# Routing hand-over at the end of the first phase: row buffers and completion counts of the last two scatter pairs, placement of the late table work, and order of the first-tile gathers

A Trainium2 kernel in raw Bass, reviewed for correctness before it was run.

## The reference

~~~python
import numpy as np
import jax
import jax.numpy as jnp
def _softmax(x, axis=-1):
    return jax.nn.softmax(x, axis=axis)
def _gelu(x):
    return jax.nn.gelu(x, approximate=True)
def _silu(x):
    return jax.nn.silu(x)
def _sigmoid(x):
    return jax.nn.sigmoid(x)
def _layernorm(x, axis=-1, eps=1e-05):
    m = jnp.mean(x, axis=axis, keepdims=True)
    v = jnp.var(x, axis=axis, keepdims=True)
    return (x - m) / jnp.sqrt(v + eps)
def _scatter_add(tgt, idx, src, axis=0):
    return tgt.at[idx].add(src)
def _segment_sum(src, seg, n):
    return jax.ops.segment_sum(src, seg, n)
kernel_name = 'mk_adaln_d1_jaxref_r4_f8030c'
def setup_inputs(seed: int=0):
    np.random.seed(seed)
    _w = jnp.asarray
    def _L0_attn_setup():
        import jax, jax.numpy as jnp
        import numpy as np
        BATCH, SEQ, D_MODEL, D_STATE = (4, 1024, 512, 256)
        key = jax.random.key(seed)
        kx, kb, kc = jax.random.split(key, 3)
        x = jax.random.normal(kx, (BATCH, SEQ, D_MODEL), dtype=jnp.float32)
        B = jax.random.normal(kb, (D_STATE, D_MODEL), dtype=jnp.float32) * 0.01
        C = jax.random.normal(kc, (D_MODEL, D_STATE), dtype=jnp.float32) * 0.01
        D = jnp.zeros((D_MODEL,), dtype=jnp.float32)
        return {'x': x, 'B': B, 'C': C, 'D': D}
    _L0_attn_in = _L0_attn_setup()
    def _L0_ffn_setup():
        import jax, jax.numpy as jnp
        import numpy as np
        E = 8
        K = 2
        DIM = 512
        INTER = 352
        N_SHARED = 2
        STD = 0.02
        key = jax.random.key(seed)
        ks = jax.random.split(key, 9)
        B, S = (2, 512)
        return {'x': jax.random.normal(ks[0], (B, S, DIM), dtype=jnp.float32), 'gate_w': jax.random.normal(ks[1], (E, DIM), dtype=jnp.float32) * STD, 'router_bias': jnp.zeros((E,), dtype=jnp.float32), 'W1': jax.random.normal(ks[2], (E, DIM, INTER), dtype=jnp.float32) * STD, 'W3': jax.random.normal(ks[3], (E, DIM, INTER), dtype=jnp.float32) * STD, 'W2': jax.random.normal(ks[4], (E, INTER, DIM), dtype=jnp.float32) * STD, 'sw1': jax.random.normal(ks[5], (N_SHARED * INTER, DIM), dtype=jnp.float32) * STD, 'sw3': jax.random.normal(ks[6], (N_SHARED * INTER, DIM), dtype=jnp.float32) * STD, 'sw2': jax.random.normal(ks[7], (DIM, N_SHARED * INTER), dtype=jnp.float32) * STD}
    _L0_ffn_in = _L0_ffn_setup()
    _L0_c = _w((lambda *s: np.random.randn(*s).astype(np.float32) * 0.05)(1, 512))
    _L0_wmod = _w((lambda *s: np.random.randn(*s).astype(np.float32) * 0.05)(512, 6 * 512) * 512 ** (-0.5))
    _d = {'L0_attn_x': _L0_attn_in['x'], 'L0_attn_B': _L0_attn_in['B'], 'L0_attn_C': _L0_attn_in['C'], 'L0_attn_D': _L0_attn_in['D'], 'L0_ffn_gate_w': _L0_ffn_in['gate_w'], 'L0_ffn_router_bias': _L0_ffn_in['router_bias'], 'L0_ffn_W1': _L0_ffn_in['W1'], 'L0_ffn_W3': _L0_ffn_in['W3'], 'L0_ffn_W2': _L0_ffn_in['W2'], 'L0_ffn_sw1': _L0_ffn_in['sw1'], 'L0_ffn_sw3': _L0_ffn_in['sw3'], 'L0_ffn_sw2': _L0_ffn_in['sw2'], 'L0_c': _L0_c, 'L0_wmod': _L0_wmod}
    _x0 = _d['L0_attn_x']
    _d['L0_attn_x'] = jax.random.normal(jax.random.fold_in(jax.random.key(seed), 1), (1, 2048, 512), dtype=_x0.dtype)
    del _x0
    return _d
def reference(L0_attn_x, L0_attn_B, L0_attn_C, L0_attn_D, L0_ffn_gate_w, L0_ffn_router_bias, L0_ffn_W1, L0_ffn_W3, L0_ffn_W2, L0_ffn_sw1, L0_ffn_sw3, L0_ffn_sw2, L0_c, L0_wmod):
    def _L0_attn_ref(x, B, C, D):
        import jax, jax.numpy as jnp
        import numpy as np
        BATCH, SEQ, D_MODEL, D_STATE = (4, 1024, 512, 256)
        state = jnp.tanh(jnp.einsum('bsd,nd->bsn', x, B))
        return jnp.einsum('bsn,dn->bsd', state, C) + D * x
    def _L0_ffn_ref(x, gate_w, router_bias, W1, W3, W2, sw1, sw3, sw2):
        import jax, jax.numpy as jnp
        import numpy as np
        E = 8
        K = 2
        DIM = 512
        INTER = 352
        N_SHARED = 2
        STD = 0.02
        B, S, D = x.shape
        X = x.reshape(-1, D)
        T = X.shape[0]
        logits = jnp.einsum('td,ed->te', X, gate_w)
        scores = jax.nn.sigmoid(logits)
        sel = scores + router_bias[None, :]
        _, idx = jax.lax.top_k(sel, K)
        w = jnp.take_along_axis(scores, idx, axis=1)
        w = w / jnp.clip(jnp.sum(w, axis=-1, keepdims=True), 1e-12)
        gate_full = jnp.zeros((T, E), dtype=w.dtype).at[jnp.arange(T)[:, None], idx].set(w)
        h1 = jnp.einsum('td,edh->eth', X, W1)
        h3 = jnp.einsum('td,edh->eth', X, W3)
        y = jnp.einsum('eth,ehd->etd', jax.nn.silu(h1) * h3, W2)
        out = jnp.einsum('etd,te->td', y, gate_full)
        shared = jnp.einsum('th,dh->td', jax.nn.silu(jnp.einsum('td,hd->th', X, sw1)) * jnp.einsum('td,hd->th', X, sw3), sw2)
        out = out + shared
        return out.reshape(B, S, D)
    x = L0_attn_x
    mod = (_silu(L0_c) @ L0_wmod).reshape(L0_c.shape[0], 6, 1, -1)
    sa, ca, ga, sb, cb, gb = (mod[:, 0], mod[:, 1], mod[:, 2], mod[:, 3], mod[:, 4], mod[:, 5])
    ga = (2 * (ga >= 0) - 1) * jnp.maximum(jnp.abs(ga), 0.25)
    gb = (2 * (gb >= 0) - 1) * jnp.maximum(jnp.abs(gb), 0.25)
    h = _layernorm(x, axis=-1) * (1 + ca) + sa
    x = x + ga * _L0_attn_ref(h, L0_attn_B, L0_attn_C, L0_attn_D)
    h = _layernorm(x, axis=-1) * (1 + cb) + sb
    x = x + gb * _L0_ffn_ref(h, L0_ffn_gate_w, L0_ffn_router_bias, L0_ffn_W1, L0_ffn_W3, L0_ffn_W2, L0_ffn_sw1, L0_ffn_sw3, L0_ffn_sw2)
    return x
_drawn_inputs = setup_inputs
def setup_inputs(seed=0):
    import zlib
    import numpy as np
    out = dict(_drawn_inputs(seed))
    spreads = {'L0_attn_D': (0.0, 0.325), 'L0_ffn_router_bias': (0.0, 0.8)}
    factors = {'L0_attn_B': 6.532,
     'L0_attn_C': 6.521,
     'L0_ffn_gate_w': 8.0,
     'L0_ffn_W1': 7.96,
     'L0_ffn_W3': 7.806,
     'L0_ffn_W2': 7.794,
     'L0_ffn_sw1': 3.999,
     'L0_ffn_sw3': 3.911,
     'L0_ffn_sw2': 3.904}
    for name, (base, spread) in spreads.items():
        noise = np.random.default_rng([zlib.crc32(name.encode()), seed]).standard_normal(out[name].shape)
        drawn = base * np.exp(spread * noise) if base else spread * noise
        out[name] = jnp.asarray(drawn.astype(out[name].dtype))
    for name, factor in factors.items():
        out[name] = (out[name] * factor).astype(out[name].dtype)
    return out
~~~

## The kernel before

This version passed the check below.

Parts that the change does not touch are left out, as marked.

~~~python
from contextlib import ExitStack
import concourse.bass as bass
from concourse import mybir
F32 = mybir.dt.float32
F32R = mybir.dt.float32r
BF16 = mybir.dt.bfloat16
I32 = mybir.dt.int32
U32 = mybir.dt.uint32
ALU = mybir.AluOpType
ACT = mybir.ActivationFunctionType
AX = mybir.AxisListType
P = 128
T, D, N, F, E = 2048, 512, 256, 352, 8
KD, KN = D // P, N // P
NT = T // P
NP = NT // 2
KF = -(-F // P)
FP = KF * P
UP = 2 * F
WSZ = KD * UP + KF * D
WDN = KD * UP
PIECES = [(0, WDN // 2), (WDN // 2, WDN), (WDN, WSZ)]
NW = len(PIECES)
SMAX = 2 * T // P + E
SMIN = 2 * T // P
R = T + P
KR, KM, KB = 12, 6, 9
UPA = UP + E
SH = KD * E
SHARED_A, SHARED_B = E + 1, E
CB = 2
NB = 2 * CB
EPS = 1e-5
BIG = 3.0e38
# ... lines 35 to 41 left out
CW = _at
TB_ROW, TB_OFF = 0, SMAX
TB_NEED = TB_OFF + SMAX + 1
TB_ORDER = TB_NEED + SMAX + 1
TB_FIN = TB_ORDER + E + 2
TB_ITERS = TB_FIN + E + 2
TB_JEND = TB_ITERS + 1
TB_PAR = TB_ITERS + 2
TBW = TB_PAR + E + 4
def build(nc, x, ccol, wmod, bt, ct, dvec, gwt, rb, w_all, consts, out):
    hs = nc.dram_tensor("hs_rows", (T, D), F32, kind="Internal").ap()
    xs = nc.dram_tensor("xs_rows", (E * R + P, D), F32, kind="Internal").ap()
    ys = nc.dram_tensor("ys_rows", (SMAX * P, D), F32, kind="Internal").ap()
    with ExitStack() as ctx:
        def sb(name, shape, dt=F32):
            return ctx.enter_context(nc.sbuf_tensor(name, shape, dt))
        def sem(name):
            return ctx.enter_context(nc.semaphore(name))
        bank = [ctx.enter_context(nc.psum_tensor(f"bank{i}", [P, 512], F32)) for i in range(8)]
# ... lines 61 to 147 left out
        hrow = [mods[:, 0:2, :], tmpa[:, :, :]]
        rowb = [raw[:, 2 * t * D:2 * t * D + 2 * D].rearrange("p (k d) -> p k d", k=2) for t in range(NB)]
        btr = xtf[:, :, :].rearrange("p b d -> p (b d)").rearrange("p (k n) -> p k n", k=KD)
        cga = h2
# ... lines 152 to 190 left out
        s_shi = sem("s_shi")
        s_slo = sem("s_slo")
        s_xa, s_xb, s_xd = sem("s_xa"), sem("s_xb"), sem("s_xd")
        s_at = sem("s_at")
        s_x1 = sem("s_x1")
        s_u = sem("s_u")
        s_h2 = sem("s_h2")
        s_nat = sem("s_nat")
        s_h2T = sem("s_h2T")
        s_lg = sem("s_lg")
        s_gwh, s_gwl = sem("s_gwh"), sem("s_gwl")
        s_sc = sem("s_sc")
        s_rt = sem("s_rt")
        s_hrow = [sem("s_hrow"), sem("s_hrow_last")]
        s_w2g = sem("s_w2g")
        s_scat = sem("s_scat")
        s_rank = sem("s_rank")
        s_row, s_tab = sem("s_row"), sem("s_tab")
        s_pad = sem("s_pad")
        w_hi, w_raw, w_ready = [sem(f"w_hi{k}") for k in range(NW)], sem("w_raw"), sem("w_ready")
        q = {}
        for sec in "ASC":
            for n in ("xt", "xhi", "xlo", "up", "silu", "g", "gt", "ghi", "glo", "dn", "y", "idx"):
                q[sec, n] = sem(f"{n}_{sec}")
            q[sec, "xin"] = [sem(f"xin{j}_{sec}") for j in range(2)]
            q[sec, "ydma"] = [sem(f"ydma{j}_{sec}") for j in range(2)]
        s_gath = [sem(f"s_gath{j}") for j in range(2)]
        s_c2, s_c3, s_c4 = sem("s_c2"), sem("s_c3"), sem("s_c4")
        s_by, s_bx, s_bidx = sem("s_by"), sem("s_bx"), sem("s_bidx")
        s_brow = [sem(f"s_brow{t}") for t in range(NB)]
        s_b1, s_b2, s_b3, s_b4, s_bout = (sem(n) for n in ("s_b1", "s_b2", "s_b3", "s_b4", "s_bout"))
        block = ctx.enter_context(nc.Block())
        WM = [1, 0, 2, 4, 3, 5]
        SLOT, LOADED, MBANK = [0, 1, 2, 0, 1, 0], [16, 16, 16, 32, 32, 48], [0, 1, 0, 1, 7, 7]
# ... lines 225 to 232 left out
        def value(eng, v):
            if isinstance(v, int):
                return v
            at[0] += 1
# ... lines 237 to 247 left out
        def h2_bank(lo, j):
            return bank[(6, 4)[j]] if lo > NP else bank[4 + j]
        def live(lag, lo, hi):
            return lo - lag >= 0 and hi - lag < NP
        def routes(lo, hi):
            return lo - 4 >= 0 and hi - 4 < NP
        def steps(eng, step, known, unrolled=False):
            for i in range(CB):
                for j in range(2):
                    step(i, j, None, "B")
            iters = known()
            for i in range(CB, CB + 2):
                for j in range(2):
                    step(i, j, None, "S")
            with eng.Fori(CB + 2, iters + CB) as i:
                for j in range(2):
                    step(i, j, None, "S")
            first = NP - 1 if unrolled else CB + 2
            for c in range(CB, first):
                for j in range(2):
                    step(iters + c, j, c, "C")
            if not unrolled:
                with eng.Fori(first, NP - 1) as c:
                    for j in range(2):
# ... lines 272 to 276 left out
        def _(sp):
# ... lines 278 to 304 left out
            piece(5)
            shared(2)
            sp.dma_start(gw[:, :, :], gwt).then_inc(l_gate, 16)
            sp.dma_start(rbias[:, :], rb.to_broadcast([P, E])).then_inc(l_gate, 16)
            sp.wait_ge(pchain, 3)
            sp.dma_start(ys[SMIN * P:, :].rearrange("(s p) d -> p s d", p=P),
                         zrow[:, :].unsqueeze(1).to_broadcast([P, SMAX - SMIN, D])).then_inc(s_pad, 16)
            sp.dma_start(xs[E * R:, :], zrow[:, :]).then_inc(s_pad, 16)
            sp.dma_start(xs[0:E * R, :].rearrange("(e r) d -> r e d", r=R)[0:P],
                         zrow[:, :].unsqueeze(1).to_broadcast([P, E, D])).then_inc(s_pad, 16)
            sp.wait_ge(s_mod, 6)
            for g in range(2, 4):
                tiles(g)
            def load(src, j, row):
                sp.dma_start(xin[:, j, :], src[bass.ds(row, P), :]).then_inc(q["S", "xin"][j], 16)
            def body(it, lo, hi):
                if lo == NP + 2:
                    sp.wait_ge(s_nat, NP * 16)
                    sp.wait_ge(s_h2T, NP)
                    for t in range(2):
                        load(hs, t, t * P)
                    sp.wait_ge(s_xd, NP)
                    sp.dma_start(hrow[1], hs[(NP - 1) * 2 * P:NP * 2 * P, :].rearrange("(b p) d -> p b d", p=P)
                                 ).then_inc(s_hrow[1], 16)
                if routes(lo, hi):
                    p = it - 4
                    left = value(sp, p * 64)
                    sp.wait_ge(s_nat, p * 16 + 16)
                    if lo > 4:
                        sp.wait_ge(s_scat, left)
                    sp.dma_start(hrow[0], hs[bass.ds(p * 2 * P, 2 * P), :].rearrange("(b p) d -> p b d", p=P)
                                 ).then_inc(s_hrow[0], 16)
                if live(2, lo, hi):
                    p = it - 2
                    sp.wait_ge(s_h2, p * 2 + 2)
                    sp.dma_start(hs[bass.ds(p * 2 * P, 2 * P), :].rearrange("(b p) d -> p b d", p=P),
                                 h2[:, :, :]).then_inc(s_nat, 16)
            sp.wait_ge(s_a12, 3)
            sp.wait_ge(s_colT, 1)
            iterations(sp, body)
            def next_b(s, j):
                row = row_of(s * 2 + (j + 3))
                sp.wait_ge(q["S", "xt"], s * 2 + (j + 2 + NB))
                load(xs, 1 - j, row)
            def next_c(s, j, tile):
                sp.wait_ge(q["S", "xt"], s * 2 + (j + 2 + NB))
                load(hs, 1 - j, tile * P)
            def row_of(n):
                return sp.value_load(ti[0:1, bass.ds(n + TB_ROW, 1)], min_val=0, max_val=E * R)
            def store_y(s, j):
                sp.wait_ge(q["S", "y"], s * 2 + (j + 1))
                sp.dma_start(ys[bass.ds(s * (2 * P) + j * P, P), :], ybuf[:, j, :]).then_inc(q["S", "ydma"][j], 16)
            def store_out(c, j):
                sp.wait_ge(s_c4, (c - CB) * 2 + (j + 1))
                sp.dma_start(out[bass.ds(c * (2 * P) + j * P, P), :], ybuf[:, j, :]).then_inc(q["C", "ydma"][j], 16)
            def store_first(t):
                sp.wait_ge(s_b4, t + 1)
                sp.dma_start(out[t * P:(t + 1) * P, :], rowb[t][:, 1, :]).then_inc(s_bout, 16)
            for t in range(2, NB):
                sp.wait_ge(q["S", "xt"], t - 1)
                load(hs, t % 2, t * P)
            sp.wait_ge(s_pad, 48)
            sp.wait_ge(s_scat, 64 * NP)
            sp.wait_ge(s_row, 1)
            for n in range(3):
                row = row_of(n)
                sp.wait_ge(q["S", "xt"], NB - 1 + n)
                load(xs, n % 2, row)
            sp.wait_ge(s_tab, 1)
            iters = pairs_of_b(sp)
            next_b(0, 0)
            next_b(0, 1)
            store_y(0, 0)
            with sp.Fori(1, iters - 2) as s:
                for j in range(2):
                    next_b(s, j)
                    store_y(s - 1 + j, 1 - j)
            next_b(iters - 2, 0)
            store_y(iters - 3, 1)
            for n in range(-3, 0):
                j = n % 2
                next_c(iters + (n - j) // 2, j, NB + n + 3)
                store_y(iters + (n - j) // 2 - 1 + j, 1 - j)
            for c in range(CB, NP):
                for j in range(2):
                    if 2 * c + j + 3 < NT:
                        next_c(iters + (c - CB), j, 2 * c + j + 3)
                    if c + j == CB:
                        store_y(iters - 1, 1)
                    elif 2 * c + j + 3 < NT:
                        store_out(c - 1 + j, 1 - j)
                    m = (c - CB) * 2 + j - 4
                    if 0 <= m < 2 * NB and m % 2 == 1:
                        store_first(m // 2)
            for c in (NP - 2, NP - 1):
                for j in range(2):
                    store_out(c, j)
            for j in range(2):
                sp.wait_ge(q["C", "ydma"][j], 16 * (NP - CB))
            sp.wait_ge(s_bout, 16 * NB)
        @block.gpsimd
        def _(pool):
# ... lines 407 to 411 left out
            def fetch_raw(row):
                pool.dma_start(raw[:, :], w_all[bass.ds(row * P, P), :]).then_inc(w_raw, 16)
            def fetch(row, off, pieces=range(NW)):
                for k in pieces:
                    a, b = PIECES[k]
                    pool.dma_start(whi[:, bass.ds(off + (SH + a), b - a)], w_all[bass.ds(row * P, P), a:b],
                                   max_dma_last_dim=8192).then_inc(w_hi[k], 16)
            def load(n, row, off, used):
# ... lines 420 to 447 left out
            def with_d(p):
# ... lines 449 to 451 left out
                pool.wait_ge(s_xb, p * 2 + 2)
                xp = x_all[:, bass.ds(p * 2, 2), :]
                pool.tensor_tensor(xp, xp, tmpa[:, :, :], ALU.add).then_inc(s_xd, 1)
            def first_root(it, lo):
# ... lines 456 to 468 left out
            def body(it, lo, hi):
# ... lines 470 to 486 left out
                    with_d(it)
                if lo == hi == 3:
                    pool.wait_ge(w_ready, NW)
                    fetch_raw(SHARED_B)
                    fetch(SHARED_B, WSZ)
                if lo in (NP, NP + 1):
                    pool.wait_ge(s_h2, (lo - 2) * 2 + 2)
                    low(1, WSZ, [[0, 1], [2]][lo - NP])
                if lo == NP + 2:
                    pool.wait_ge(w_ready, 2 * NW)
                    for t in range(2):
                        pool.wait_ge(q["S", "xin"][t], 16)
                    fetch_raw(0)
                def scatter(p, last):
                    landed, known = 16 if last else value(pool, p * 16 + 16), value(pool, p * KR + KR)
                    pool.wait_ge(s_fold, 1)
                    pool.wait_ge(s_hrow[last], landed)
                    pool.wait_ge(s_rt, known)
                    for j in range(2):
                        for k in range(2):
                            pool.indirect_dma_start(
                                xs[:, :], bass.IndirectOffsetOnAxis(ap=idx4[last][:, 2 * j + k:2 * j + k + 1], axis=0),
                                hrow[last][:, j, :], None).then_inc(s_scat, 16)
                if lo == NP + 2:
                    hi_part(0, lambda: pool.wait_ge(q["A", "up"], NT))
                    hi_part(1, lambda: None)
                if routes(lo, hi):
                    scatter(it - 4, 0)
                if lo == NP + 2:
                    scatter(it - 3, 1)
                    hi_part(2, lambda: pool.wait_ge(q["A", "dn"], NT))
            body(0, 0, 0)
            pool.wait_ge(s_t, 2)
            pool.wait_ge(s_modc, 1)
            for j in range(2):
                pool.tensor_tensor(tmpa[:, j, :], tbuf[:, j, :], mods[:, 1, :], ALU.mult).then_inc(s_xa, 1)
            body(1, 1, 1)
            pool.wait_ge(s_xa, 2)
            pool.wait_ge(s_modc, 2)
            for j in range(2):
                pool.tensor_tensor(tmpa[:, j, :], tmpa[:, j, :], mods[:, 0, :], ALU.add).then_inc(s_xb, 1)
            pool.wait_ge(s_ga, 1)
            pool.wait_ge(l_attn, 32)
            pool.tensor_tensor(a12[:, 0, :], dbc, mods[:, 2, :], ALU.mult).then_inc(s_a12, 1)
            pool.wait_ge(s_a12, 1)
# ... lines 532 to 549 left out
            def table(at, low_, high_):
                return pool.value_load(ti[0:1, bass.ds(at, 1)], min_val=low_, max_val=high_)
            def table(at, low_, high_):
                return pool.value_load(ti[0:1, bass.ds(at, 1)], min_val=low_, max_val=high_)
            pool.wait_ge(s_tab, 1)
            low(2, 0)
            jend = table(TB_JEND, 3, E + 2)
            pool.wait_ge(w_ready, 3 * NW)
            load(3, table(TB_ORDER + 1, 0, E), WSZ, NB)
            with pool.Fori(3, jend) as n:
                row = table(n + (TB_ORDER - 1), 0, E)
                fin = table(n + (TB_FIN - 2), NB, SMAX + NB)
                off = table(n + (TB_PAR + 1), 0, WSZ)
                pool.wait_ge(w_ready, (n + 1) * NW)
# ... lines 564 to 570 left out
            def gather(c, j):
# ... lines 572 to 574 left out
                pool.wait_ge(q["C", "idx"], known)
                if not (isinstance(c, int) and c == CB):
                    pool.wait_ge(s_c2, used)
                for k, dst in ((0, tbuf), (1, xtf)):
                    pool.indirect_dma_start(dst[:, j, :], None, ys[:, :],
                                            bass.IndirectOffsetOnAxis(ap=idx[j][k][:, :], axis=0)
                                            ).then_inc(s_gath[j], 16)
            def gather_first(t, k):
                pool.wait_ge(s_bidx, 1)
                pool.indirect_dma_start(rowb[t][:, k, :], None, ys[:, :],
                                        bass.IndirectOffsetOnAxis(ap=idxb[:, 2 * t + k:2 * t + k + 1], axis=0)
                                        ).then_inc(s_brow[t], 16)
            for j in range(2):
                gather(CB, j)
            for c in range(CB + 1, NP):
                for j in range(2):
                    gather(c, j)
                    n = (c - CB - 1) * 2 + j
                    if n < 2 * NB:
                        gather_first(n // 2, n % 2)
        @block.scalar
        def _(act):
            def high(i, j, src):
                act.wait_ge(q["S", "xt"], i * 2 + (j + 1))
                act.activation(xbh[:, j, :], src[:, :], ACT.Copy).then_inc(q["S", "xhi"], 1)
            def high_a(p, lo):
                act.wait_ge(s_h2T, p + 1)
                if lo > 3:
                    act.wait_ge(q["A", "up"], p * 2)
                for j in range(2):
                    act.activation(xah[:, j, :], h2_bank(lo, j)[:, :], ACT.Copy).then_inc(q["A", "xhi"], 1)
            def hidden(p, j, lo):
                n = p * 2 + (j + 1)
                act.wait_ge(q["A", "up"], n)
                if lo > 3 or j:
                    act.wait_ge(q["A", "g"], p * 2 + j)
                act.activation(s1[:, :], bank[2][:, E:E + F], ACT.Silu).then_inc(q["A", "silu"], 1)
                act.activation(lg[:, bass.ds(p * 2 + j, 1), :].rearrange("p a e -> p (a e)"), bank[2][:, 0:E],
                               ACT.Copy).then_inc(s_lg, 1)
                if lo == NP + 1 and j == 1:
# ... lines 615 to 622 left out
            def scores(p):
                act.wait_ge(s_lg, p * 2 + 2)
                act.activation(sc[:, bass.ds(p * 2, 2), :], lg[:, bass.ds(p * 2, 2), :],
                               ACT.Sigmoid).then_inc(s_sc, 1)
            def first_weights(k):
# ... lines 628 to 640 left out
            def normalise(it):
# ... lines 642 to 644 left out
                for j in range(2):
                    xt = x_all[:, bass.ds(it * 2 + j, 1), :].rearrange("p a d -> p (a d)")
                    act.activation(tbuf[:, j, :], xt, ACT.Identity, bias=nm1[:, j:j + 1],
                                   scale=rs1[:, j:j + 1]).then_inc(s_t, 1)
# ... lines 649 to 683 left out
            def modulation(i):
                m = WM[i]
                act.wait_ge(s_mod, i + 1)
                act.activation(mods[:, m, :], bank[MBANK[i]][:, :], ACT.Identity,
                               bias=const("ones")[:, 0:1] if m in (1, 4) else zrow[:, 0:1]).then_inc(s_modc, 1)
            act.wait_ge(pchain, 3)
            def magnitude(i):
                act.wait_ge(s_sign, 1 if i == 2 else 2)
                act.activation(mods[:, WM[i], :], bank[MBANK[i]][:, :], ACT.Abs, scale=2.0).then_inc(s_abs, 1)
            modulation(0)
# ... lines 694 to 699 left out
            act.activation(chi[:, :, :], cga[:, :, :], ACT.Copy).then_inc(s_chi, 1)
            modulation(3)
            first_weights(0)
            turned(1, 2)
            first_weights(1)
            modulation(4)
            normalise(2)
            states(1, 2)
            magnitude(5)
            act.wait_ge(l_gate, 32)
            act.activation(whi_a[:, :, 0:E], gw[:, :, :], ACT.Copy).then_inc(s_gwh, 1)
            iterations(act, body, 3)
            def result(i, j):
                act.wait_ge(q["S", "dn"], i * 2 + (j + 1))
                if isinstance(i, int) and i == CB:
                    act.wait_ge(s_scat, 64 * NP)
                else:
                    act.wait_ge(q["S", "ydma"][j], (i - CB) * 16)
                act.activation(ybuf[:, j, :], bank[5 + j][:, :], ACT.Copy).then_inc(q["S", "y"], 1)
            def step(i, j, c, sec):
                first, last = sec == "B" and i + j == 0, sec == "C" and isinstance(c, int) and c * 2 + j == NT - 1
                early = sec == "B" and i == 0
                def next_high():
                    if not first:
                        act.wait_ge(q["S", "up"], i * 2 + j)
                    high(i + j, 1 - j, bank[j])
                if not last and not early:
                    next_high()
                act.wait_ge(q["S", "up"], i * 2 + (j + 1))
                if first:
                    act.wait_ge(q["A", "g"], NT)
                else:
                    act.wait_ge(q["S", "g"], i * 2 + j)
                act.activation(s1[:, :], bank[2][:, 0:F], ACT.Silu).then_inc(q["S", "silu"], 1)
# ... lines 734 to 736 left out
                if first:
                    act.wait_ge(q["A", "dn"], NT)
                else:
                    act.wait_ge(q["S", "dn"], i * 2 + j)
                act.activation(gth[:, :], bank[4][:, 0:FP], ACT.Copy).then_inc(q["S", "ghi"], 1)
                if (sec == "S" and not (isinstance(i, int) and i + j == CB)) or (sec == "C" and isinstance(c, int) and c + j == CB):
                    result(i - 1 + j, 1 - j)
            def known():
# ... lines 745 to 748 left out
        def _(pe):
# ... lines 750 to 776 left out
            def transposes(dst, src):
                for k in range(KD):
                    mm = pe.transpose(dst[:, k * P:(k + 1) * P], src[:, k * P:(k + 1) * P], ident)
                return mm
            def up(sec, i, j, off, there=None):
                xh, xl = (xah, xal) if sec == "A" else (xbh, xbl)
                pe.wait_ge(q[sec, "xlo"], i * 2 + (j + 1))
# ... lines 784 to 797 left out
                mm.then_inc(q[sec, "up"], 1)
            def down(sec, i, j, off, to, there=None):
                pe.wait_ge(q[sec, "glo"], i * 2 + (j + 1))
                if there:
# ... lines 802 to 861 left out
            def body(it, lo, hi):
# ... lines 863 to 895 left out
                if live(3, lo, hi):
                    pe.wait_ge(q["A", "xlo" if lo > NP else "xhi"], (it - 3) * 2 + 2)
                    pe.wait_ge(q["A", "g"], (it - 3) * 2 + 1)
                    turn_g(bank[4]).then_inc(q["A", "gt"], 1)
# ... lines 900 to 959 left out
            def step(i, j, c, sec):
# ... lines 961 to 988 left out
                else:
                    if isinstance(i, int):
                        if CB * 2 >= i * 2 + j - 2 > 0:
                            pe.wait_ge(s_by, i * 2 + j - 2)
                        elif i * 2 + j - 2 > 0:
                            pe.wait_ge(q["S", "y"], i * 2 + j - 2 - NB)
                    elif c is None or isinstance(c, int) and (c - CB) * 2 + j <= 2:
                        pe.wait_ge(q["S", "y"], i * 2 + (j - 2 - NB))
                    else:
                        pe.wait_ge(q["C", "y"], c * 2 + (j - 2 - NB))
                    down("S", i - 1 + j, 1 - j, before, 5, 2 * NW if before is WSZ else need_dn[1 - j])
                if sec == "B" and i + j == CB:
# ... lines 1001 to 1011 left out
            iters = steps(pe, step, lambda: pairs_of_b(pe))
            pe.wait_ge(q["C", "y"], NT - 2 - NB)
            down("S", iters + (NP - 1), 1, pe.snap(off_b[1], min_val=0, max_val=WSZ), 5)
        @block.vector
        def _(dve):
# ... lines 1017 to 1026 left out
            for k in range(KD):
                dve.tensor_scalar(silb[k], const("ones"), sil[:, k:k + 1], None, ALU.mult).then_inc(s_silb, 1)
            def guard(i, sign, done):
                g, m = bank[MBANK[i]][:, :], mods[:, WM[i], :]
                dve.wait_ge(s_mod, i + 1)
                dve.tensor_scalar(sign, g, 0.0, 0.5, ALU.is_ge, ALU.subtract).then_inc(s_sign, 1)
                dve.wait_ge(s_sign, 1 if i == 2 else 2)
                dve.wait_ge(s_abs, 1 if i == 2 else 2)
                dve.scalar_tensor_tensor(m, m, 0.5, sign, ALU.max, ALU.mult).then_inc(done, 1)
            first8 = const("io")[:, 0:E]
# ... lines 1037 to 1049 left out
            def finish_a(p, j, lo):
                dve.wait_ge(q["A", "dn"], p * 2 + (j + 1))
                xt = x_all[:, bass.ds(p * 2 + j, 1), :].rearrange("p a d -> p (a d)")
                dve.tensor_tensor(xt, bank[j][:, :], xt, ALU.add).then_inc(q["A", "y"], 1)
            def route(p, lo, *which):
                pair = bass.ds(p * 2, 2)
                others = sel[:, :, :].unsqueeze(2).to_broadcast([P, 2, E, E])
                own = sel[:, :, :].unsqueeze(3).to_broadcast([P, 2, E, E])
                for n in which:
                    if n == 0:
                        dve.wait_ge(s_sc, p + 1)
                        ins = dve.tensor_tensor(sel[:, :, :], sc[:, pair, :],
                                                rbias[:, :].unsqueeze(1).to_broadcast([P, 2, E]), ALU.add)
                    else:
                        dve.wait_ge(s_rt, p * KR + n)
                    if n == 1:
# ... lines 1066 to 1073 left out
                    if n == 5:
                        ins = dve.tensor_scalar(mask[:, :, :], rank[:, :, :], 2.0, None, ALU.is_lt)
                    if n == 6:
                        ins = dve.tensor_tensor(oh[:, pair, :, :], rank[:, :, :].unsqueeze(2).to_broadcast([P, 2, 2, E]),
                                                which2, ALU.is_equal)
                    if n == 7:
                        dve.wait_ge(s_rank, p + 1)
                        ins = dve.tensor_tensor(rc[:, :, :], bank[7][:, 2 * E:4 * E].rearrange("p (t e) -> p t e", e=E),
                                                rbase[:, :].unsqueeze(1).to_broadcast([P, 2, E]), ALU.add)
                    if n == 8:
                        ins = dve.tensor_tensor(rbase[:, :], bank[7][:, 4 * E:5 * E], rbase[:, :], ALU.add)
                    if n == 9:
                        ins = dve.tensor_tensor(ra[:, :, :, :], rc[:, :, :].unsqueeze(2).to_broadcast([P, 2, 2, E]),
                                                oh[:, pair, :, :], ALU.mult)
                    if n == 10:
                        ins = dve.tensor_reduce(pos[:, pair, :], ra[:, :, :, :], AX.X, ALU.add)
                    if n == 11:
                        last = isinstance(p, int) and p == NP - 1
                        if lo > 4 and not last:
                            dve.wait_ge(s_scat, p * 64)
                        rows_of_pair = idx4[last][:, :].rearrange("p (t k) -> p t k", k=2)
                        with nc.allow_low_precision(reason="whole numbers under 2**24"):
                            ins = dve.tensor_reduce(rows_of_pair, ra[:, :, :, :], AX.X, ALU.add)
                    ins.then_inc(s_rt, 1)
            r0 = slice(0, 1)
            S, J = SMAX, E + 2
            one = const("ones")[r0, 0:E]
            tl0 = tl[r0, :]
            total, last_n = cum[r0, E - 1:E], ordn[:, E - 1:E]
            steps_c = const("steps")[r0, :]
            def over(v, n):
                return v[r0, :].unsqueeze(1).to_broadcast([1, n, E])
            def per(c, n):
                return c.unsqueeze(2).to_broadcast([1, n, E])
# ... lines 1108 to 1113 left out
            def table_rows():
# ... lines 1115 to 1120 left out
                link(dve.tensor_reduce(tl[:, :], b3, AX.X, ALU.add))
                link(dve.tensor_scalar(ne[:, :], tl0, 1.0, None, ALU.min), False)
                link(dve.tensor_tensor_scan(cum[:, :], const("ones")[:, 0:E], tl[:, :], 0.0, ALU.mult, ALU.add), False)
                link(dve.tensor_scalar(lead[:, 0:E], tl[:, :], -float(P), float(P), ALU.mult, ALU.add), False)
# ... lines 1125 to 1134 left out
                link(dve.tensor_copy(tq[:, S:S + 1], last_n))
                link(dve.tensor_scalar(tr[:, :], tr[:, :], lead[r0, 0:1], None, ALU.add))
                dve.scalar_tensor_tensor(ti[:, TB_ROW:TB_ROW + S], steps_c, float(P), tr[:, :],
                                         ALU.mult, ALU.add).then_inc(s_row, 1)
            def table_rest():
                link(dve.tensor_scalar(tqi[:, :], tq[:, :], 0.0, None, ALU.add), False)
                link(dve.tensor_scalar(ti[:, TB_NEED:TB_NEED + S], tq[:, 0:S], float(NW), 2.0 * NW,
                                       ALU.mult, ALU.add), False)
                link(dve.tensor_scalar(ti[:, TB_NEED + S:TB_NEED + S + 1], last_n, float(NW), 2.0 * NW,
                                       ALU.mult, ALU.add), False)
                link(dve.tensor_scalar(ev[:, :], const("even")[r0, :], total, None, ALU.is_lt))
                link(dve.tensor_scalar(tqi[:, :], tqi[:, :], 1, None, ALU.bitwise_and), False)
                link(dve.tensor_reduce(tr[:, 0:1], ev[:, :], AX.X, ALU.add), False)
                link(dve.tensor_tensor(done, over(ordn, J), per(const("jseq")[r0, :], J), ALU.is_lt), False)
# ... lines 1149 to 1162 left out
            def turned_low(p, lo):
# ... lines 1164 to 1166 left out
                for j in range(2):
                    t = slice(j * P, (j + 1) * P)
                    dve.tensor_tensor(tlo[:, :, t], bank[2 + j][:, :].rearrange("p (k m) -> p k m", k=KD),
                                      thi[:, :, t].bitcast(F32), ALU.subtract).then_inc(s_tlo, 1)
            def normalise(it, lo, after=lambda j: None):
                dve.wait_ge(s_rs1, it + 1)
                if lo > 0:
# ... lines 1174 to 1313 left out
            for k in range(KD):
                dve.tensor_scalar(bhi[:, k, :], btr[:, k, :], cols[:, 1, k:k + 1], None, ALU.mult).then_inc(s_bhi, 1)
            turned_low(0, 1)
            dve.wait_ge(s_bhi, KD)
# ... lines 1318 to 1349 left out
            def routed():
# ... lines 1351 to 1369 left out
                dve.tensor_copy(idxb[:, :].rearrange("p (t k) -> p t k", k=2),
                                pos[:, 0:NB, :]).then_inc(s_bidx, 1)
            def offsets(c, j):
                if not (isinstance(c, int) and c == CB):
                    dve.wait_ge(s_gath[j], (c - CB) * 32)
                for k in range(2):
                    dve.tensor_copy(idx[j][k][:, :], pos[:, bass.ds(c * 2 + j, 1), k]).then_inc(q["C", "idx"], 1)
            def finish_b(t):
                y = bank[5 + t % 2][:, :]
# ... lines 1379 to 1382 left out
            def finish_first(t, half):
                y0, y1, w = rowb[t][:, 0, :], rowb[t][:, 1, :], [wts[:, t:t + 1, k] for k in range(2)]
                if half == 0:
                    dve.wait_ge(s_brow[t], 32)
                    dve.tensor_scalar(y0, y0, w[0], None, ALU.mult).then_inc(s_b1, 1)
                    dve.wait_ge(s_b1, t + 1)
                    dve.scalar_tensor_tensor(y1, y1, w[1], y0, ALU.mult, ALU.add).then_inc(s_b2, 1)
                else:
                    dve.wait_ge(s_b2, t + 1)
                    dve.tensor_tensor(y1, y1, mods[:, 5, :], ALU.mult).then_inc(s_b3, 1)
                    dve.wait_ge(s_b3, t + 1)
                    dve.tensor_tensor(y1, y1, x_all[:, t, :], ALU.add).then_inc(s_b4, 1)
            def finish(i, c, j, iters):
# ... lines 1396 to 1399 left out
                if c == CB:
                    dve.wait_ge(q["S", "ydma"][j], iters * 16)
                else:
                    dve.wait_ge(q["C", "ydma"][j], (c - CB) * 16)
                w = [wts[:, c * 2 + j:c * 2 + j + 1, k] for k in range(2)]
# ... lines 1405 to 1413 left out
            def step(i, j, c, sec):
                first, last = sec == "B" and i + j == 0, sec == "C" and c * 2 + j == NT - 1
                early = sec == "B" and i == 0
                def next_lows():
                    if not first:
                        dve.wait_ge(q["S", "up"], i * 2 + j)
                    lows(i + j, 1 - j, bank[j])
                if not last and not early:
                    next_lows()
                if sec == "B" and i * 2 + j == 1:
                    dve.wait_ge(q["A", "y"], NT)
                    table_rows()
                s0 = sec == "S" and isinstance(i, int) and i + j == CB
                if s0:
                    routed()
                dve.wait_ge(q["S", "silu"], i * 2 + (j + 1))
                dve.wait_ge(q["S", "up"], i * 2 + (j + 1))
                if first:
                    dve.wait_ge(q["A", "gt"], NT)
                else:
                    dve.wait_ge(q["S", "gt"], i * 2 + j)
                if first:
                    route(NP - 1, NP + 3, *range(KM + 1, KR))
                dve.tensor_tensor(gbuf[:, 0:F], s1[:, :], bank[3][:, 0:F], ALU.mult).then_inc(q["S", "g"], 1)
                if sec == "B" and i * 2 + j == 1:
                    table_rest()
                m = (c - CB) * 2 + j - 3 if sec == "C" else -1
                if 0 <= m < 2 * NB:
                    finish_first(m // 2, m % 2)
                if early:
                    next_lows()
                if first:
                    finish_a(NP - 1, 1, NP + 3)
                dve.wait_ge(q["S", "ghi"], i * 2 + (j + 1))
                if first:
                    dve.wait_ge(q["A", "dn"], NT)
                else:
                    dve.wait_ge(q["S", "dn"], i * 2 + j)
                dve.tensor_tensor(gtl[:, :], bank[4][:, 0:FP], gth[:, :].bitcast(F32),
                                  ALU.subtract).then_inc(q["S", "glo"], 1)
                if sec == "B" and not first or s0:
                    finish_b(i * 2 + j - 1)
                if sec == "S" and isinstance(i, int) and i == CB + 1:
                    offsets(CB, j)
                if sec == "C" and c + j > CB:
                    finish(i - 1 + j, c - 1 + j, 1 - j, held[0])
                    if not last:
                        offsets(c + j, 1 - j)
            def known():
# ... lines 1463 to 1467 left out
def kernel(L0_attn_x, L0_attn_B, L0_attn_C, L0_attn_D, L0_ffn_gate_w, L0_ffn_router_bias, L0_ffn_W1,
# ... lines 1469 to 1493 left out
    put("io", np.tile(np.arange(E), 2))
    put("io8", np.tile(np.arange(E) + E, 2))
# ... lines 1496 to 1516 left out
    args = [nc.dram_tensor(k, a.shape, mybir.dt.from_np(a.dtype), kind="ExternalInput").ap()
            for k, a in arrays.items()]
    res = nc.dram_tensor("out", (T, D), F32, kind="ExternalOutput").ap()
# ... lines 1520 to 1523 left out
~~~

## The change

The last two token pairs swap row buffers. Pair NP-2 now uses the spare buffer `hrow[1]` with `idx4[1]`, so its scatter need not wait for pair NP-3's, and pair NP-1 takes `hrow[0]` once pair NP-3 has left it. Pair NP-2 gets its own completion semaphore `s_scat2`, because its scatter may now overlap the one before. On the vector engine the second half of the tile tables moves behind the split of the next tile, and each first-tile gather after the first is issued one slot earlier, so that data sits ready sooner.

~~~diff
--- before.py
+++ after.py
@@ -202,9 +202,9 @@
         s_sc = sem("s_sc")
         s_rt = sem("s_rt")
         s_hrow = [sem("s_hrow"), sem("s_hrow_last")]
         s_w2g = sem("s_w2g")
-        s_scat = sem("s_scat")
+        s_scat, s_scat2 = sem("s_scat"), sem("s_scat2")
         s_rank = sem("s_rank")
         s_row, s_tab = sem("s_row"), sem("s_tab")
         s_pad = sem("s_pad")
         w_hi, w_raw, w_ready = [sem(f"w_hi{k}") for k in range(NW)], sem("w_raw"), sem("w_ready")
@@ -316,25 +316,28 @@
             for g in range(2, 4):
                 tiles(g)
             def load(src, j, row):
                 sp.dma_start(xin[:, j, :], src[bass.ds(row, P), :]).then_inc(q["S", "xin"][j], 16)
+            def rows_of_pair(p, b):
+                sp.dma_start(hrow[b], hs[bass.ds(p * 2 * P, 2 * P), :].rearrange("(b p) d -> p b d", p=P)
+                             ).then_inc(s_hrow[b], 16)
             def body(it, lo, hi):
                 if lo == NP + 2:
                     sp.wait_ge(s_nat, NP * 16)
                     sp.wait_ge(s_h2T, NP)
                     for t in range(2):
                         load(hs, t, t * P)
                     sp.wait_ge(s_xd, NP)
-                    sp.dma_start(hrow[1], hs[(NP - 1) * 2 * P:NP * 2 * P, :].rearrange("(b p) d -> p b d", p=P)
-                                 ).then_inc(s_hrow[1], 16)
-                if routes(lo, hi):
+                    rows_of_pair(NP - 2, 1)
+                    sp.wait_ge(s_scat, 64 * (NP - 2))
+                    rows_of_pair(NP - 1, 0)
+                elif routes(lo, hi):
                     p = it - 4
                     left = value(sp, p * 64)
                     sp.wait_ge(s_nat, p * 16 + 16)
                     if lo > 4:
                         sp.wait_ge(s_scat, left)
-                    sp.dma_start(hrow[0], hs[bass.ds(p * 2 * P, 2 * P), :].rearrange("(b p) d -> p b d", p=P)
-                                 ).then_inc(s_hrow[0], 16)
+                    rows_of_pair(p, 0)
                 if live(2, lo, hi):
                     p = it - 2
                     sp.wait_ge(s_h2, p * 2 + 2)
                     sp.dma_start(hs[bass.ds(p * 2 * P, 2 * P), :].rearrange("(b p) d -> p b d", p=P),
@@ -363,9 +366,10 @@
             for t in range(2, NB):
                 sp.wait_ge(q["S", "xt"], t - 1)
                 load(hs, t % 2, t * P)
             sp.wait_ge(s_pad, 48)
-            sp.wait_ge(s_scat, 64 * NP)
+            sp.wait_ge(s_scat, 64 * (NP - 1))
+            sp.wait_ge(s_scat2, 64)
             sp.wait_ge(s_row, 1)
             for n in range(3):
                 row = row_of(n)
                 sp.wait_ge(q["S", "xt"], NB - 1 + n)
@@ -498,23 +502,25 @@
                         pool.wait_ge(q["S", "xin"][t], 16)
                     fetch_raw(0)
                 def scatter(p, last):
                     landed, known = 16 if last else value(pool, p * 16 + 16), value(pool, p * KR + KR)
+                    if isinstance(p, int) and p == NP - 1:
+                        landed = 16 * (NP - 1)
                     pool.wait_ge(s_fold, 1)
                     pool.wait_ge(s_hrow[last], landed)
                     pool.wait_ge(s_rt, known)
                     for j in range(2):
                         for k in range(2):
                             pool.indirect_dma_start(
                                 xs[:, :], bass.IndirectOffsetOnAxis(ap=idx4[last][:, 2 * j + k:2 * j + k + 1], axis=0),
-                                hrow[last][:, j, :], None).then_inc(s_scat, 16)
+                                hrow[last][:, j, :], None).then_inc(s_scat2 if last else s_scat, 16)
                 if lo == NP + 2:
                     hi_part(0, lambda: pool.wait_ge(q["A", "up"], NT))
                     hi_part(1, lambda: None)
                 if routes(lo, hi):
-                    scatter(it - 4, 0)
+                    scatter(it - 4, lo == NP + 2)
                 if lo == NP + 2:
-                    scatter(it - 3, 1)
+                    scatter(it - 3, 0)
                     hi_part(2, lambda: pool.wait_ge(q["A", "dn"], NT))
             body(0, 0, 0)
             pool.wait_ge(s_t, 2)
             pool.wait_ge(s_modc, 1)
@@ -589,10 +595,12 @@
             for c in range(CB + 1, NP):
                 for j in range(2):
                     gather(c, j)
                     n = (c - CB - 1) * 2 + j
-                    if n < 2 * NB:
-                        gather_first(n // 2, n % 2)
+                    if n == 0:
+                        gather_first(0, 0)
+                    if n + 1 < 2 * NB:
+                        gather_first((n + 1) // 2, (n + 1) % 2)
         @block.scalar
         def _(act):
             def high(i, j, src):
                 act.wait_ge(q["S", "xt"], i * 2 + (j + 1))
@@ -711,9 +719,10 @@
             iterations(act, body, 3)
             def result(i, j):
                 act.wait_ge(q["S", "dn"], i * 2 + (j + 1))
                 if isinstance(i, int) and i == CB:
-                    act.wait_ge(s_scat, 64 * NP)
+                    act.wait_ge(s_scat, 64 * (NP - 1))
+                    act.wait_ge(s_scat2, 64)
                 else:
                     act.wait_ge(q["S", "ydma"][j], (i - CB) * 16)
                 act.activation(ybuf[:, j, :], bank[5 + j][:, :], ACT.Copy).then_inc(q["S", "y"], 1)
             def step(i, j, c, sec):
@@ -1087,10 +1096,12 @@
                                                 oh[:, pair, :, :], ALU.mult)
                     if n == 10:
                         ins = dve.tensor_reduce(pos[:, pair, :], ra[:, :, :, :], AX.X, ALU.add)
                     if n == 11:
-                        last = isinstance(p, int) and p == NP - 1
-                        if lo > 4 and not last:
+                        last = isinstance(p, int) and p == NP - 2
+                        if isinstance(p, int) and p == NP - 1:
+                            dve.wait_ge(s_scat, (NP - 2) * 64)
+                        elif lo > 4 and not last:
                             dve.wait_ge(s_scat, p * 64)
                         rows_of_pair = idx4[last][:, :].rearrange("p (t k) -> p t k", k=2)
                         with nc.allow_low_precision(reason="whole numbers under 2**24"):
                             ins = dve.tensor_reduce(rows_of_pair, ra[:, :, :, :], AX.X, ALU.add)
@@ -1434,15 +1445,15 @@
                     dve.wait_ge(q["S", "gt"], i * 2 + j)
                 if first:
                     route(NP - 1, NP + 3, *range(KM + 1, KR))
                 dve.tensor_tensor(gbuf[:, 0:F], s1[:, :], bank[3][:, 0:F], ALU.mult).then_inc(q["S", "g"], 1)
-                if sec == "B" and i * 2 + j == 1:
-                    table_rest()
                 m = (c - CB) * 2 + j - 3 if sec == "C" else -1
                 if 0 <= m < 2 * NB:
                     finish_first(m // 2, m % 2)
                 if early:
                     next_lows()
+                if sec == "B" and i * 2 + j == 1:
+                    table_rest()
                 if first:
                     finish_a(NP - 1, 1, NP + 3)
                 dve.wait_ge(q["S", "ghi"], i * 2 + (j + 1))
                 if first:
~~~

## The check

The check is the build for the chip, then a run in the instruction-level simulator with its race detector on. The run must end, and the outputs must be finite and agree with the reference within bounds. The ways it can end:

A. it passes
B. a data race: two accesses to the same memory (SBUF, PSUM or DRAM) that nothing orders, a PSUM bank conflict among them
C. a semaphore race: a wait that different increments can meet, or an increment or clear that is not ordered with a wait and can change what the wait sees
D. deadlock or hang: instructions wait on each other for ever, whether the build finds the cycle, the simulator stops, or the run times out
E. NaN or inf turns up in an output or on the way
F. wrong values: finite, but they differ from the reference by more than the check allows
G. a read of memory that was never written or still holds another tile's data, or an access out of bounds
H. the build refuses the kernel: no space, an operand or instruction that the hardware rules do not allow, or a check of the builder such as low-precision accumulation
I. the chip stops the program with an error

## The review, before the run

Sizes: NP = 8, NT = 16, CB = 2, NB = 4, KR = 12. The end iterations are taken to be unrolled with integer `it`, the last being NP+2 = 10.

**Scatter counts.** `s_scat` receives 4×16 = 64 from each of pairs 0 to 5 (384), then 64 from pair 7, for 448 in all. `s_scat2` receives 64 from pair 6. SP and the scalar engine now wait for `64 * (NP - 1)` = 448 and for 64, so both totals are reached exactly. Every visible wait for `64 * NP` was changed.

**Can pair 7 satisfy a wait for 384 too early?**
- SP issues `rows_of_pair(NP - 1, 0)` only after `sp.wait_ge(s_scat, 64 * (NP - 2))`. Pair 7's scatter needs those rows.
- The vector engine waits for 384 before its n == 11 write. Pool's scatter needs `s_rt` at 96, which comes after that write.
- Pair 6 can overlap pair 5, but it counts on `s_scat2`, so it cannot fill in for pair 5.

**`hrow` counts.** `s_hrow[0]` gets six loads, then pair 7's, giving 112. The override `landed = 16 * (NP - 1)` is 112, where the old formula would have asked for 128. `s_hrow[1]` gets one load and Pool waits for 16.

**`hrow` reuse.** `hrow[1]` is `tmpa`. Its load still follows `sp.wait_ge(s_xd, NP)`, at the same place in SP's program. `hrow[0]` is reloaded after pairs 0 to 5 have finished. The dropped per-pair `s_nat` wait is covered by `s_nat, NP * 16`.

**`idx4`.** Pair 6 writes `idx4[1]`, which has no earlier reader, so it needs no wait. Pair 7 writes `idx4[0]`, last read by pair 5, after the wait for 384. Pool's `scatter(it - 4, lo == NP + 2)` and `scatter(it - 3, 0)` choose the same halves. In the dynamic loop `lo` is a plain integer, so the flag is False.

**`xs`.** Scatters 5 and 6 may now be in flight together, and 6 and 7 already could be. Each token-choice slot has its own row. Loads from `xs` follow both final waits.

**Deadlock around the scatters.** The wait for 384 moved from pair 6's routing to pair 7's, so it falls later. Pair 5's scatter sits at Pool's iteration 9, ahead of anything that needs pair 7's routing. No cycle appears.

**`table_rest` after `next_lows`.** This is a real order reversal, so its dependencies matter. At step (0, 1), `next_lows` needs `up` at 1 and the third tile's transpose and high part. SP loads that tile from `hs` in `for t in range(2, NB)`, before its `s_tab` wait. The scalar engine's `next_high` needs `up` and `xt`, and the preceding silu needs `g` from step (0, 0). Section B uses the shared weights (`2 * NW`), which Pool prepares before its own `s_tab` wait. Nothing that feeds `next_lows` waits for the table. The table operations keep their mutual order and end before the B section does.

**`gather_first`.** n runs 0 to 9. n = 0 issues (0,0) and (0,1), and n = 1 to 6 issue (1,0) to (3,1). That is eight gathers, each once, so `s_brow[t]` still reaches 32. `finish_first(m // 2, m % 2)` needs index m+1 for even m, now issued at n = m instead of n = m+1, which only adds slack. The targets lie in `raw`. The old first gather into it was issued at this same point after `gather(3, 0)`, and the later ones move up by one slot after all weight use.

**Other checks.** Shapes and dtypes of both halves match, `bass.ds` takes integers, only one semaphore is added, and the arithmetic is unchanged.

**Least trust.** The switch of buffer for pairs 6 and 7 spans three engines and relies on `isinstance(p, int)` in the unrolled tail. A further `s_scat` wait in unshown code expecting 512 would hang. The shown users of the two buffers give no sign of one.

Chances: A 88%, B 4%, C 2%, D 3%, E 0.5%, F 1.5%, G 0.5%, H 0.4%, I 0.1%.

Forecast: A

## The result

The version passed the check.

## An earlier try

An earlier version of this change failed with a semaphore race:

~~~text
SemaphoreRace: Pool (I-801) increments semaphore 173:s_scat from 384 to 400 and is not ordered after SP (I-150)'s wait for it >= 384, which can be met by Pool (I-779) (incremented it to 336), Pool (I-782) (incremented it to 352), Pool (I-785) (incremented it to 368), Pool (I-788) (incremented it to 384) and also by Pool (I-782) (incremented it to 352), Pool (I-785) (incremented it to 368), Pool (I-788) (incremented it to 384) and this update: on hardware the wait may pass after either.
~~~

From that version to this one:

~~~diff
--- before.py
+++ after.py
@@ -197,19 +197,19 @@
         s_h2 = sem("s_h2")
         s_nat = sem("s_nat")
         s_h2T = sem("s_h2T")
         s_lg = sem("s_lg")
         s_gwh, s_gwl = sem("s_gwh"), sem("s_gwl")
         s_sc = sem("s_sc")
         s_rt = sem("s_rt")
         s_hrow = [sem("s_hrow"), sem("s_hrow_last")]
         s_w2g = sem("s_w2g")
-        s_scat = sem("s_scat")
+        s_scat, s_scat2 = sem("s_scat"), sem("s_scat2")
         s_rank = sem("s_rank")
         s_row, s_tab = sem("s_row"), sem("s_tab")
         s_pad = sem("s_pad")
         w_hi, w_raw, w_ready = [sem(f"w_hi{k}") for k in range(NW)], sem("w_raw"), sem("w_ready")
         q = {}
         for sec in "ASC":
             for n in ("xt", "xhi", "xlo", "up", "silu", "g", "gt", "ghi", "glo", "dn", "y", "idx"):
                 q[sec, n] = sem(f"{n}_{sec}")
             q[sec, "xin"] = [sem(f"xin{j}_{sec}") for j in range(2)]
@@ -361,19 +361,20 @@
                 sp.wait_ge(s_c4, (c - CB) * 2 + (j + 1))
                 sp.dma_start(out[bass.ds(c * (2 * P) + j * P, P), :], ybuf[:, j, :]).then_inc(q["C", "ydma"][j], 16)
             def store_first(t):
                 sp.wait_ge(s_b4, t + 1)
                 sp.dma_start(out[t * P:(t + 1) * P, :], rowb[t][:, 1, :]).then_inc(s_bout, 16)
             for t in range(2, NB):
                 sp.wait_ge(q["S", "xt"], t - 1)
                 load(hs, t % 2, t * P)
             sp.wait_ge(s_pad, 48)
-            sp.wait_ge(s_scat, 64 * NP)
+            sp.wait_ge(s_scat, 64 * (NP - 1))
+            sp.wait_ge(s_scat2, 64)
             sp.wait_ge(s_row, 1)
             for n in range(3):
                 row = row_of(n)
                 sp.wait_ge(q["S", "xt"], NB - 1 + n)
                 load(xs, n % 2, row)
             sp.wait_ge(s_tab, 1)
             iters = pairs_of_b(sp)
             next_b(0, 0)
             next_b(0, 1)
@@ -505,19 +506,19 @@
                     if isinstance(p, int) and p == NP - 1:
                         landed = 16 * (NP - 1)
                     pool.wait_ge(s_fold, 1)
                     pool.wait_ge(s_hrow[last], landed)
                     pool.wait_ge(s_rt, known)
                     for j in range(2):
                         for k in range(2):
                             pool.indirect_dma_start(
                                 xs[:, :], bass.IndirectOffsetOnAxis(ap=idx4[last][:, 2 * j + k:2 * j + k + 1], axis=0),
-                                hrow[last][:, j, :], None).then_inc(s_scat, 16)
+                                hrow[last][:, j, :], None).then_inc(s_scat2 if last else s_scat, 16)
                 if lo == NP + 2:
                     hi_part(0, lambda: pool.wait_ge(q["A", "up"], NT))
                     hi_part(1, lambda: None)
                 if routes(lo, hi):
                     scatter(it - 4, lo == NP + 2)
                 if lo == NP + 2:
                     scatter(it - 3, 0)
                     hi_part(2, lambda: pool.wait_ge(q["A", "dn"], NT))
             body(0, 0, 0)
@@ -713,19 +714,20 @@
             normalise(2)
             states(1, 2)
             magnitude(5)
             act.wait_ge(l_gate, 32)
             act.activation(whi_a[:, :, 0:E], gw[:, :, :], ACT.Copy).then_inc(s_gwh, 1)
             iterations(act, body, 3)
             def result(i, j):
                 act.wait_ge(q["S", "dn"], i * 2 + (j + 1))
                 if isinstance(i, int) and i == CB:
-                    act.wait_ge(s_scat, 64 * NP)
+                    act.wait_ge(s_scat, 64 * (NP - 1))
+                    act.wait_ge(s_scat2, 64)
                 else:
                     act.wait_ge(q["S", "ydma"][j], (i - CB) * 16)
                 act.activation(ybuf[:, j, :], bank[5 + j][:, :], ACT.Copy).then_inc(q["S", "y"], 1)
             def step(i, j, c, sec):
                 first, last = sec == "B" and i + j == 0, sec == "C" and isinstance(c, int) and c * 2 + j == NT - 1
                 early = sec == "B" and i == 0
                 def next_high():
                     if not first:
                         act.wait_ge(q["S", "up"], i * 2 + j)
~~~

## Which parts matter

Each of these was run through the same check:

- the change without its part at lines 327 to 336 (from `sp.dma_start(hrow[1], hs[(NP - 1) * 2 * P:NP * 2 * P, :].rearrange("(b`) of the kernel before: gave wrong values ("output 0 (1, 2048, 512): relative error 6.693e-01 (under 2e-2 is asked for); farthest at (0, 2009, 294): 10.485710144042969 for -21.739986419677734")
- the change without its part at lines 367 to 502 (from `sp.wait_ge(s_scat, 64 * NP)`) of the kernel before: deadlocked ("DeadlockException: Deadlock detected! / simulate(): machine quiescent with 15 timeline(s) still parked — deadlock: /   core 0 I-1485: parked on SemWait { wait: SyncWait { sync_type: semaphore, id: 200, ant_name: Some("xt_S"), wait_mode: sem_ge_imm, wait_value: Some(5), wait_reg: None }, receive_overhead_ns: 8 }")

## Why

**Pair 6 on its own semaphore.** NP is 8, and each pair adds four increments of 16. Pairs 0 to 5 bring `s_scat` to 384. SP reloads `hrow[0]` for pair 7 after `sp.wait_ge(s_scat, 64 * (NP - 2))`, which must mean that pair 5's scatter has finished reading that buffer.

Pair 6 reads `hrow[1]` and `idx4[1]`, so nothing makes it wait for pair 5 to complete. In the earlier try it still counted on `s_scat`. The detector named its first increment, "from 384 to 400", as able to stand in for one of pair 5's four (336, 352, 368, 384). SP could then have overwritten `hrow[0]` under a running scatter.

`.then_inc(s_scat2 if last else s_scat, 16)` removes pair 6 from that count. The two final waits were split to match: 7 × 64 = 448 on `s_scat` and 64 on `s_scat2`.

**Pair 7 still on `s_scat`.** This is safe because its increments follow both waits for 384. SP waits, then loads `hrow[0]`, and Pool waits for that load. The vector engine waits `dve.wait_ge(s_scat, (NP - 2) * 64)` before writing `idx4[0]`, and Pool waits for `s_rt` at 96, which that write completes.

**Which rows sit in which buffer.** SP must load pair 6 into `hrow[1]` and pair 7 into `hrow[0]`. With the old SP lines left in, the counts still fit. Pairs 0 to 6 make seven loads of `hrow[0]`, which is 112, and `hrow[1]` gets 16.

Only the contents were exchanged: pair 7's rows went to pair 6's places and the reverse. That run gave wrong values, relative error 6.693e-01, farthest at token 2009. Pair 7 covers tokens 1792 to 2047. No wait could have caught this.

**The changed totals.** The second run kept the old SP total and dropped `landed = 16 * (NP - 1)`. It deadlocked.

- Pool's `scatter(it - 3, 0)` would then ask `s_hrow[0]` for 128. SP's program holds seven loads of that buffer, so the count ends at 112.
- SP's last load of it, `rows_of_pair(NP - 1, 0)`, comes before SP's final scatter wait. That wait would ask `s_scat` for 512, which can reach 448 at most.

This is not a ring of engines: each wait asks for increments that no instruction is left to give. By count either would hang alone; the run does not separate them. The printed wait, `xt_S` for 5, fits `high(2, 0)`, which asks for 2·2 + 0 + 1. The fifth tile is the first one loaded from `xs`, and SP loads it only after that final scatter wait. The message does not name the engine.

**Table work.** `table_rest()` now follows `next_lows()`. At step (0, 1) that call needs the third tile, which SP loads in `for t in range(2, NB)`, ahead of its `s_tab` wait. So the split does not wait for the table.

**First-tile gathers.** At n = 0 the code issues gathers 0 and 1, and at n = 1 to 6 it issues 2 to 7. Each `s_brow[t]` therefore reaches 32. Without the `n == 0` branch `s_brow[0]` would stop at 16. With the old bound n = 7 would index `rowb[4]` in a list of four. Neither slip was run.

**Not settled.** No run above isolates the table move, the gather order, the `idx4` choice or the scalar engine's new waits. For these there is the pass of the whole version and the counting. No run shows the time gained.

## On a chip

The pass says nothing about speed on a chip, and no timing is shown. The Trainium skill's page "DMA: Bandwidth & Descriptors" says that nothing orders DMAs across the engines and that only the full increment means the data has landed. The scatter totals in the printed code fit that rule, but the newly possible overlap of pairs 5 and 6 has not been run on a chip.

## The review in hindsight

The forecast was right. The step that decided it was: "Pair 6 can overlap pair 5, but it counts on `s_scat2`, so it cannot fill in for pair 5." That is the point on which the earlier try failed. The bullets above it close the other half, by showing that pair 7 stays behind both waits for 384.

The buffer counts (112, where the old formula asks for 128) were also right, and the deadlocked run agrees with them.

Two arguments are thinner than they look. "The later ones move up by one slot after all weight use" quotes no line that ends the use of `raw`. The deadlock bullet speaks of the vector engine's wait for 384 and leaves out SP, whose own wait for 384 now comes after its load for pair 6. Neither changes the result.

The row exchange was checked by buffer and index half, but the review did not say that the counts alone would fit the wrong assignment too. The first run with a part left out shows that they do.

## What to carry to other kernels

When a transfer is freed to overlap the one before it, look for every wait for a partial total on their shared semaphore: the freed transfer's increments can meet it in place of the missing ones. Give the freed transfer its own semaphore, then recompute every total on both. When two buffers exchange users, check the contents as well as the counts, since the counts can fit while the rows are swapped.
